# A change to a kernel

A Trainium2 kernel in Tile. Each change is traced through the code before it is run; then its result is given, and at the end why.

## The inputs

From the reference program:

~~~python
kernel_name = 'mk_sandwich_d1_jaxref_r2_320b6b'
_drawn_inputs = setup_inputs
def setup_inputs(seed: int=0):
    np.random.seed(seed)
    _w = jnp.asarray
    def _L0_attn_setup():
        import jax, jax.numpy as jnp
        import numpy as np
        D_MODEL = 512
        NUM_HEADS = 16
        HEAD_DIM = D_MODEL // NUM_HEADS
        ALPHA = 1.0
        key = jax.random.key(seed)
        ks = jax.random.split(key, 9)
        B, T, D = (2, 1024, D_MODEL)
        s = 1.0 / np.sqrt(D)
        inp = {'x': jax.random.normal(ks[0], (B, T, D), dtype=jnp.float32), 'Wq': jax.random.uniform(ks[1], (D, D), jnp.float32, -s, s), 'bq': jax.random.uniform(ks[2], (D,), jnp.float32, -s, s), 'Wk': jax.random.uniform(ks[3], (D, D), jnp.float32, -s, s), 'bk': jax.random.uniform(ks[4], (D,), jnp.float32, -s, s), 'Wv': jax.random.uniform(ks[5], (D, D), jnp.float32, -s, s), 'bv': jax.random.uniform(ks[6], (D,), jnp.float32, -s, s), 'Wo': jax.random.uniform(ks[7], (D, D), jnp.float32, -s, s), 'bo': jax.random.uniform(ks[8], (D,), jnp.float32, -s, s)}
        return inp
    _L0_attn_in = _L0_attn_setup()
    def _L0_ffn_setup():
        import jax, jax.numpy as jnp
        import numpy as np
        IN_FEATURES = 512
        ACT_BITS = 4
        def _hadamard(size: int) -> np.ndarray:
            h = np.array([[1.0]], dtype=np.float64)
            while h.shape[0] < size:
                h = np.block([[h, h], [h, -h]])
            return (h / np.sqrt(size)).astype(np.float32)
        def _quantize_activations(x, bits=ACT_BITS):
            pos = 2 ** (bits - 1) - 1
            neg = 2 ** (bits - 1)
            scale = jnp.clip(jnp.max(jnp.abs(jax.lax.stop_gradient(x)), axis=-1, keepdims=True), 1e-05) / pos
            q = jnp.clip(jnp.round(x / scale), -neg, pos) * scale
            return x + jax.lax.stop_gradient(q - x)
        def _ternary_quantize_ste(w):
            scale = jnp.clip(jnp.mean(jnp.abs(jax.lax.stop_gradient(w)), axis=1, keepdims=True), 1e-05)
            n = w / scale
            tern = jnp.where(n > 0.5, 1.0, jnp.where(n < -0.5, -1.0, 0.0))
            q = tern * scale
            return w + jax.lax.stop_gradient(q - w)
        key = jax.random.key(seed)
        k1, k2 = jax.random.split(key)
        x = jax.random.normal(k1, (8, 4096, IN_FEATURES), dtype=jnp.float32)
        bound = 1.0 / np.sqrt(IN_FEATURES)
        weight = jax.random.uniform(k2, (512, IN_FEATURES), dtype=jnp.float32, minval=-bound, maxval=bound)
        return {'x': x, 'weight': weight}
    _L0_ffn_in = _L0_ffn_setup()
    _d = {'L0_attn_x': _L0_attn_in['x'], 'L0_attn_Wq': _L0_attn_in['Wq'], 'L0_attn_bq': _L0_attn_in['bq'], 'L0_attn_Wk': _L0_attn_in['Wk'], 'L0_attn_bk': _L0_attn_in['bk'], 'L0_attn_Wv': _L0_attn_in['Wv'], 'L0_attn_bv': _L0_attn_in['bv'], 'L0_attn_Wo': _L0_attn_in['Wo'], 'L0_attn_bo': _L0_attn_in['bo'], 'L0_ffn_weight': _L0_ffn_in['weight']}
    _x0 = _d['L0_attn_x']
    _d['L0_attn_x'] = jax.random.normal(jax.random.fold_in(jax.random.key(seed), 1), (8, 1024, 512), dtype=_x0.dtype)
    del _x0
    return _d
def setup_inputs(seed=0):
    import zlib
    import numpy as np
    out = dict(_drawn_inputs(seed))
    spreads = {}
    factors = {}
    for name, (base, spread) in spreads.items():
        noise = np.random.default_rng([zlib.crc32(name.encode()), seed]).standard_normal(out[name].shape)
        drawn = base * np.exp(spread * noise) if base else spread * noise
        out[name] = jnp.asarray(drawn.astype(out[name].dtype))
    for name, factor in factors.items():
        out[name] = (out[name] * factor).astype(out[name].dtype)
    return out
~~~

## The kernel

This version passes the check below. Parts that the changes do not touch are left out, as marked.

~~~python
import math
from contextlib import ExitStack
import concourse.bass as bass
import concourse.tile as tile
from concourse import mybir
from concourse.masks import make_identity
from concourse._compat import with_exitstack
F32 = mybir.dt.float32
BF16 = mybir.dt.bfloat16
I32 = mybir.dt.int32
AF = mybir.ActivationFunctionType
ALU = mybir.AluOpType
AX = mybir.AxisListType
P = 128
B, T, D = 8, 1024, 512
H, HD = 16, 32
KD = D // P
CT = 512
NCHUNK = T // CT
TPC = CT // P
HPG = P // HD
NG = H // HPG
EPS = 1e-5
SCALE_MIN = 1e-5
QPOS = 7.0
MASKED = -3.0e38
ROUND = 12582912.0
ROOT_HD = math.sqrt(HD)
SLACK = 1.01
BAND_LIMIT = 12.5
NORM, REST = 4, 14
# ... lines 32 to 47 left out
):
    nc = tc.nc
    PSUM = bass.MemoryType.PSUM
    xf = x.rearrange("b t d -> (b t) d")
    of = out.rearrange("b t d -> (b t) d")
    const = ctx.enter_context(tc.tile_pool(name="const", bufs=1))
    ident = const.tile([P, P], F32, name="ident")
    make_identity(nc, ident)
    ident_bf = const.tile([P, P], BF16, name="ident_bf")
    nc.vector.tensor_copy(ident_bf, ident)
    neghalf = const.tile([P, TPC], F32, name="neghalf")
    nc.gpsimd.memset(neghalf, -0.5)
    round_col = const.tile([P, 1], F32, name="round_col")
    nc.gpsimd.memset(round_col, ROUND)
    half1 = const.tile([P, 1], F32, name="half1")
    nc.gpsimd.memset(half1, 0.5)
    ones = const.tile([P, P], F32, name="ones")
    nc.gpsimd.memset(ones, 1.0)
    decay_cols = const.tile([P, 2, 2], F32, name="decay_cols")
# ... lines 67 to 76 left out
    head_rows = const.tile([P, HD], BF16, name="head_rows")
# ... lines 78 to 80 left out
    bq_sb = const.tile([P, KD], F32, name="bq_sb")
    bk_sb = const.tile([P, KD], F32, name="bk_sb")
    bvT_sb = const.tile([P, KD], F32, name="bvT_sb")
    had_sb = const.tile([P, P], F32, name="had_sb")
    had0_sb = const.tile([P, P], F32, name="had0_sb")
    bqk_step = const.tile([P, 2, 2], F32, name="bqk_step")
    bo2 = const.tile([P, D], F32, name="bo2")
    allmax = const.tile([P, 1], F32, name="allmax")
    nc.gpsimd.memset(allmax, 0.0)
    ternT = const.tile([P, KD, D], BF16, name="ternT")
    wscale_row = const.tile([P, D], F32, name="wscale_row")
    def rstd_of(small, var, n, name):
        r = small.tile([P, n], F32, tag=f"rstd{n}", name=name)
        nc.gpsimd.tensor_scalar(r, var, EPS, None, ALU.add)
        nc.gpsimd.tensor_tensor(r, r, neghalf[:, :n], ALU.pow)
        return r
    def stats(small, src, name):
        st = small.tile([P, 6], F32, tag="st", name=f"st_{name}")
        mv = small.tile([P, 2], F32, tag="mv", name=f"mv_{name}")
        nc.vector.bn_stats(st, src)
        nc.vector.bn_aggr(mv, st)
        return mv
    def norm_in(pools, row0, xnT, t, name):
        xc = pools.row.tile([P, D], F32, tag="xc", name=f"xc_{name}", bufs=2)
# ... lines 105 to 108 left out
        xn = pools.row.tile([P, D], F32, tag="w", name=f"xn_{name}", bufs=1)
        nmr = pools.small.tile([P, 1], F32, tag="nmr", name=f"nmr_{name}")
# ... lines 111 to 114 left out
        pt = pools.ps_m.tile([P, KD, P], F32, tag="pm", name=f"xnT_ps_{name}")
# ... lines 116 to 119 left out
    def project(pools, name, lhs, rhs):
        ps = pools.ps_m.tile([P, D], F32, tag="pm", name=f"{name}_ps")
        for k in range(KD):
            nc.tensor.matmul(ps, lhs(k), rhs(k), start=(k == 0), stop=(k == KD - 1))
        return ps
    def project_qk(pools, which, w, bias_sb, dst, xnT, o, n):
        osl = slice(o * P, (o + 1) * P)
        ps = project(pools, f"{which}_{n}_{o}", lambda k: w[:, k, osl], lambda k: xnT[:, k, :])
        nc.scalar.activation(dst[:, o, :], ps, AF.Identity, bias=bias_sb[:, o : o + 1])
    def project_v(pools, w, v, xnT, t, n):
        tsl = slice(t * P, (t + 1) * P)
        ps = project(pools, f"v_{n}_{t}", lambda k: xnT[:, k, tsl], lambda k: w[:, k, :])
        nc.scalar.copy(v[:, t, :], ps)
    def rest(pools, n, row0, oT, warm=(0, 0, 0), last=False, made=None, homes=("wT", "qi")):
        row, small = pools.row, pools.small
        yield
        xr = row.tile([P, D], F32, tag="u3" if last else "xr", name=f"xr_{n}", bufs=1)
        nc.sync.dma_start(xr, xf[row0, :])
        if not made:
            ps = project(pools, f"o_{n}", oT, lambda k: wo_sb[:, k, :])
        yield
        if made:
            y = made()
        else:
            y = row.tile([P, D], F32, tag="y", name=f"y_{n}", bufs=2)
# ... lines 145 to 147 left out
        ca = small.tile([P, 1], F32, tag="ca", name=f"ca_{n}")
        nc.gpsimd.tensor_scalar(ca, mva[:, 0:1], ra, -1.0, ALU.mult, ALU.mult)
        yield
        x1 = row.tile([P, D], F32, tag="x1", name=f"x1_{n}", bufs=3)
        nc.vector.scalar_tensor_tensor(x1, y, ra, xr, ALU.mult, ALU.add)
        half = D // 2
        u = row.tile([P, D], F32, tag=homes[0], name=f"u_{n}", bufs=1)
# ... lines 155 to 157 left out
        w = row.tile([P, 2, 2, P], F32, tag="w", name=f"w_{n}", bufs=1)
# ... lines 159 to 161 left out
        pt = pools.ps_m.tile([P, KD, P], F32, tag="pm", name=f"wT_ps_{n}")
# ... lines 163 to 166 left out
        wT = row.tile([P, KD, P], F32, tag=homes[0], name=f"wT_{n}", bufs=1)
        nc.scalar.copy(wT, pt)
        yield
        xh = pools.ps_m.tile([P, D], F32, tag="pm", name=f"h_{n}_ps")
# ... lines 171 to 180 left out
        var = small.tile([P, 1], F32, tag="var", name=f"var_{n}")
# ... lines 182 to 184 left out
        rb = small.tile([P, 1], F32, tag="rstd1", name=f"rstd_b_{n}")
# ... lines 186 to 188 left out
        sc = small.tile([P, 1], F32, tag="sc", name=f"sc_{n}")
# ... lines 190 to 192 left out
        isc = small.tile([P, 1], F32, tag="isc", name=f"isc_{n}")
# ... lines 194 to 196 left out
        qf = row.tile([P, D], F32, tag=homes[0], name=f"qf_{n}", bufs=1)
        nc.scalar.activation(qf, xh, AF.Identity, bias=round_col, scale=isc)
        qi = row.tile([P, D], BF16, tag=homes[1], name=f"qi_{n}", bufs=1)
        nc.vector.tensor_scalar(qi, qf, ROUND, QPOS, ALU.subtract, ALU.min)
        yield
        pq = pools.ps_m.tile([P, KD, P], BF16, tag="pm", name=f"qiT_ps_{n}")
# ... lines 203 to 206 left out
        qiT = row.tile([P, KD, P], BF16, tag=homes[1], name=f"qiT_{n}", bufs=1)
# ... lines 208 to 211 left out
        y2 = row.tile(
# ... lines 213 to 218 left out
        cc = small.tile([P, 1], F32, tag="cc", name=f"cc_{n}")
        if last:
            nc.vector.tensor_scalar(mvc[:, 0:1], mvc[:, 0:1], -1.0, None, ALU.mult)
            nc.vector.scalar_tensor_tensor(cc, mvc[:, 0:1], rc, ca, ALU.mult, ALU.add)
            yield
            left, right = slice(0, half), slice(half, D)
            nc.scalar.activation(y2[:, right], y2[:, right], AF.Identity, bias=cc, scale=rc)
            nc.vector.tensor_scalar(y2[:, left], y2[:, left], rc, cc, ALU.mult, ALU.add)
            for cols in (left, right):
                nc.vector.tensor_tensor(y2[:, cols], y2[:, cols], x1[:, cols], ALU.add)
                nc.sync.dma_start(of[row0, cols], y2[:, cols])
            yield
            return
        nc.gpsimd.tensor_scalar(cc, mvc[:, 0:1], rc, -1.0, ALU.mult, ALU.mult)
        nc.gpsimd.tensor_tensor(cc, cc, ca, ALU.add)
        yield
        nc.scalar.activation(y2, y2, AF.Identity, bias=cc, scale=rc)
        nc.gpsimd.tensor_tensor(y2, y2, x1, ALU.add)
        nc.sync.dma_start(of[row0, :], y2)
        yield
    class Pools:
        pass
    class Banks:
        def __init__(self, pool):
            self.pool, self.turn, self.named = pool, 0, None
        def tile(self, shape, dtype, tag, name):
            at, self.named = self.turn if self.named is None else self.named, None
            self.turn = (at + 1) % 3
            return self.pool.tile(shape, dtype, tag=f"{tag}{at}", name=name)
    def band():
        es = ExitStack()
        pools = Pools()
        pools.row = es.enter_context(tc.tile_pool(name="row", bufs=2))
        pools.small = es.enter_context(tc.tile_pool(name="small", bufs=4))
        big = es.enter_context(tc.tile_pool(name="big", bufs=2))
        wts = es.enter_context(tc.tile_pool(name="wts", bufs=1))
        pools.ps_m = Banks(es.enter_context(tc.tile_pool(name="ps_m", bufs=1, space=PSUM)))
        ps_s = es.enter_context(tc.tile_pool(name="ps_s", bufs=1, space=PSUM))
        ps_a = es.enter_context(tc.tile_pool(name="ps_a", bufs=1, space=PSUM))
        small, row = pools.small, pools.row
        class Chunk:
            def __init__(self, at):
                self.at = at
                self.b, self.c = divmod(at, NCHUNK)
                self.n = f"{self.b}_{self.c}"
                self.made = [None, None]
        def norm_tile(ch, t):
            if t == 0:
                ch.xnT = big.tile([P, KD, CT], F32, tag="xnT", name=f"xnT_{ch.n}")
            r0 = ch.b * T + ch.c * CT + t * P
            return norm_in(pools, slice(r0, r0 + P), ch.xnT, t, f"{ch.n}_{t}")
        def norms_of(ch, which, srcs):
            ps = pools.ps_m.tile([P, CT], F32, tag="pm", name=f"n{which}_{ch.n}")
            for g, sq in enumerate(srcs):
                nc.tensor.matmul(
                    ps[g * HD : (g + 1) * HD, :], head_rows, sq, start=True, stop=True
                )
            return ps
        def largest_of(ch, which, ps):
            m = small.tile([P, 1], F32, tag=f"m{which}", name=f"m{which}_{ch.n}")
            nc.vector.tensor_reduce(m, ps, AX.X, ALU.max)
            return m
        def squares(ch, which, src):
            sq = row.tile([P, KD, CT], BF16, tag="sq", name=f"sq{which}_{ch.n}", bufs=1)
            for o in range(0, KD, 2):
                nc.scalar.activation(sq[:, o : o + 2, :], src[:, o : o + 2, :], AF.Square)
            return [sq[:, o, :] for o in range(KD)]
        HB = 2
        HW = HB * P
        class Weight:
            def __init__(self, w, name):
                self.w, self.name = w, name
                self.a11, self.a12 = w[:, :HB, :HW], w[:, HB:, :HW]
                self.a21, self.a22 = w[:, :HB, HW:], w[:, HB:, HW:]
            def combine(self):
                made = []
                for i in (1, 2, 4):
                    made.append(wts.tile([P, HB, HW], F32, name=f"{self.name}_s{i}"))
                s1, s2, s4 = made
                nc.gpsimd.tensor_tensor(s1, self.a21, self.a22, ALU.add)
                nc.gpsimd.tensor_tensor(s2, s1, self.a11, ALU.subtract)
                nc.gpsimd.tensor_tensor(s4, self.a12, s2, ALU.subtract)
                self.parts = {1: self.a11, 2: self.a12, 3: s4, 5: s1, 6: s2}
            def replace(self, engine=nc.gpsimd):
                engine.tensor_tensor(self.a21, self.a11, self.a21, ALU.subtract)
                engine.tensor_scalar(self.a22, self.a22, -1.0, None, ALU.mult)
                self.parts.update({4: self.a22, 7: self.a21})
        class Projections:
            ORDER = (1, 2, 6, 7, 5, 4, 3)
            def __init__(self, ch, before):
                self.ch, self.before, self.done, self.undrained = ch, before, 0, []
                x = ch.xnT
                self.parts = {1: x[:, :HB, :HW], 2: x[:, HB:, :HW], 3: x[:, HB:, HW:]}
                ch.qT = big.tile([P, KD, CT], F32, tag="qT", name=f"qT_{ch.n}")
                ch.kT = big.tile([P, KD, CT], F32, tag="kT", name=f"kT_{ch.n}")
                ch.v = big.tile([P, TPC, D], F32, tag="v", name=f"v_{ch.n}")
            def combine(self, which, engine=nc.gpsimd):
                x = self.ch.xnT
                b11, b12 = x[:, :HB, :HW], x[:, :HB, HW:]
                b21, b22 = x[:, HB:, :HW], x[:, HB:, HW:]
                if which == 0:
                    t = big.tile([P, KD, HB, HW], F32, tag="T", name=f"T_{self.ch.n}", bufs=1)
                    self.t = t
                    engine.tensor_tensor(t[:, 0], b12, b11, ALU.subtract)
                    engine.tensor_tensor(t[:, 1], b22, t[:, 0], ALU.subtract)
                    self.parts.update({5: t[:, 0], 6: t[:, 1]})
                elif which == 1:
                    engine.tensor_tensor(self.t[:, 2], b22, b12, ALU.subtract)
                    self.parts[7] = self.t[:, 2]
                else:
                    engine.tensor_tensor(self.t[:, 3], self.t[:, 1], b21, ALU.subtract)
                    self.parts[4] = self.t[:, 3]
            def product(self):
                kind, at = divmod(self.done, len(self.ORDER))
                self.done += 1
                which = self.ORDER[at]
                name = f"{'qkv'[kind]}{which}_{ch.n}"
                w, x = weights[kind].parts[which], self.parts[which]
                ps = pools.ps_m.tile([P, HB, HW], F32, tag="pm", name=f"{name}_ps")
                for o in range(HB):
                    osl = slice(o * P, (o + 1) * P)
                    for i in range(HB):
                        a, b = (x, w) if kind == 2 else (w, x)
                        nc.tensor.matmul(
                            ps[:, o, :], a[:, i, osl], b[:, i, :], start=(i == 0), stop=(i == HB - 1)
                        )
                self.undrained.append((kind, which, ps, name))
            def drain(self):
                ch = self.ch
                kind, which, ps, name = self.undrained.pop(0)
                dst = (ch.qT, ch.kT, ch.v)[kind]
                lo, hi = slice(0, HB), slice(HB, KD)
                left, right = slice(0, HW), slice(HW, 2 * HW)
                c11, c22 = dst[:, lo, left], dst[:, hi, right]
                c12, c21 = dst[:, lo, right], dst[:, hi, left]
                if kind == 2:
                    c12, c21 = c21, c12
                if which == 1:
                    self.u = row.tile([P, HB, HW], F32, tag="u2", name=f"u2_{name}", bufs=1)
                    if kind == 2:
                        nc.scalar.copy(self.u, ps)
                    else:
                        for o in range(HB):
                            nc.scalar.activation(
                                self.u[:, o, :],
                                ps[:, o, :],
                                AF.Identity,
                                bias=(bq_sb, bk_sb)[kind][:, o : o + 1],
                            )
                elif which == 2:
                    nc.vector.tensor_tensor(c11, ps, self.u, ALU.add)
                elif which == 6:
                    nc.vector.tensor_tensor(self.u, ps, self.u, ALU.add)
                elif which == 7:
                    self.u3 = row.tile([P, HB, HW], F32, tag="u3", name=f"u3_{name}", bufs=1)
                    if kind == 2:
                        nc.vector.tensor_tensor(self.u3, ps, self.u, ALU.add)
                    else:
                        for o in range(HB):
                            nc.vector.scalar_tensor_tensor(
                                self.u3[:, o, :],
                                ps[:, o, :],
                                bqk_step[:, kind, o : o + 1],
                                self.u[:, o, :],
                                ALU.add,
                                ALU.add,
                            )
                elif which == 5:
                    nc.vector.tensor_tensor(c22, ps, self.u3, ALU.add)
                    nc.vector.tensor_tensor(self.u, ps, self.u, ALU.add)
                elif which == 4:
                    nc.vector.tensor_tensor(c21, ps, self.u3, ALU.add)
                else:
                    nc.vector.tensor_tensor(c12, ps, self.u, ALU.add)
            def square(self):
                ch = self.ch
                self.sq = squares(ch, "k", ch.kT) if self.done >= 14 else squares(ch, "q", ch.qT)
            def bound(self):
                self.which = "q" if self.done < 14 else "k"
                self.norms = norms_of(self.ch, self.which, self.sq)
            def largest(self):
                if self.which == "q":
                    self.ch.mq = largest_of(self.ch, "q", self.norms)
                else:
                    self.ch.mk = largest_of(self.ch, "k", self.norms)
                    self.multiply()
            def multiply(self):
                ch, before = self.ch, self.before
                if ch.c:
                    mk = small.tile([P, 1], F32, tag="mkb", name=f"mkb_{ch.n}")
                    nc.vector.tensor_tensor(mk, ch.mk, before.mk, ALU.max)
                    mb = small.tile([P, 1], F32, tag="mb", name=f"mb_{ch.n}")
# ... lines 411 to 415 left out
                m2 = small.tile([P, 1], F32, tag="m2", name=f"m2_{ch.n}")
                nc.vector.tensor_tensor(m2, ch.mq, mk, ALU.mult)
                self.diag = diagonal(m2, ch.n)
            def shift(self, engine=nc.gpsimd):
                ch = self.ch
                shift = small.tile([P, 1], F32, tag="shift", name=f"shift_{ch.n}")
                nc.gpsimd.tensor_tensor(shift, spread_max(self.diag, ch.n), half1, ALU.pow)
                engine.tensor_scalar(shift, shift, -SLACK, -0.5, ALU.mult, ALU.add)
                engine.tensor_scalar(shift, shift, ROUND, None, ALU.add)
                engine.tensor_scalar(shift, shift, ROUND, None, ALU.subtract)
                ch.bias = small.tile([P, 2, 2], F32, tag="bias", name=f"bias_{ch.n}")
                engine.tensor_scalar(ch.bias, decay_cols, shift, None, ALU.add)
        class Output:
            def __init__(self, ch, half):
                x = ch.oT[half]
                self.n = f"{ch.n}_{half}"
                self.b11, self.b12 = x[:, :HB, :P], x[:, :HB, P:]
                self.b21, self.b22 = x[:, HB:, :P], x[:, HB:, P:]
                self.y = [None, None]
                ch.made[half] = self
            def combine(self, which):
                if which == 0:
                    self.t0 = row.tile([P, HB, P], F32, tag="t0", name=f"t0_{self.n}", bufs=1)
                    nc.gpsimd.tensor_tensor(self.t0, self.b12, self.b11, ALU.subtract)
                elif which == 1:
                    self.t1 = row.tile([P, HB, P], F32, tag="t1", name=f"t1_{self.n}", bufs=1)
                    nc.gpsimd.tensor_tensor(self.t1, self.b22, self.t0, ALU.subtract)
                    nc.gpsimd.tensor_tensor(self.b12, self.b22, self.b12, ALU.subtract)
                    self.parts = {
                        1: self.b11, 2: self.b21, 3: self.b22, 5: self.t0, 6: self.t1, 7: self.b12,
                    }
                else:
                    nc.vector.tensor_tensor(self.b21, self.t1, self.b21, ALU.subtract)
                    self.parts[4] = self.b21
            def products(self, *which):
                name = "_".join(map(str, which))
                ps = pools.ps_m.tile([P, 2, HW], F32, tag="pm", name=f"o{name}_{self.n}_ps")
                for at, i in enumerate(which):
                    for k in range(HB):
                        nc.tensor.matmul(
                            ps[:, at, :],
                            self.parts[i][:, k, :],
                            wo.parts[i][:, k, :],
                            start=(k == 0),
                            stop=(k == HB - 1),
                        )
                self.ps = {i: ps[:, at, :] for at, i in enumerate(which)}
            def drain(self, which):
                ps = self.ps[which]
                left, right = slice(0, HW), slice(HW, D)
                add = nc.vector.tensor_tensor
                if which in (2, 5):
                    tt = which // 5
                    self.y[tt] = row.tile(
                        [P, D], F32, tag="y", name=f"y_{self.n}_{tt}", bufs=2
                    )
                if which == 1:
                    self.u = row.tile([P, HW], F32, tag="ou", name=f"ou_{self.n}", bufs=1)
# ... lines 474 to 476 left out
                elif which == 6:
                    add(self.u, ps, self.u, ALU.add)
                    self.u3 = row.tile([P, HW], F32, tag="ou3", name=f"ou3_{self.n}", bufs=1)
# ... lines 480 to 489 left out
        def diagonal(col, n):
            diag = row.tile([P, P], F32, tag="diag", name=f"diag_{n}", bufs=1)
            nc.vector.tensor_scalar(diag, ident, col, None, ALU.mult)
            return diag
        def spread_max(diag, n):
            ps = pools.ps_m.tile([P, P], F32, tag="pm", name=f"m_ps_{n}")
            nc.tensor.matmul(ps, ones, diag, start=True, stop=True)
            m = small.tile([P, 1], F32, tag="spread", name=f"spread_{n}")
            nc.vector.tensor_reduce(m, ps, AX.X, ALU.max)
            return m
        class Unit:
            def __init__(self, ch, before, u):
                self.ch, self.before = ch, before
                self.half, self.g = divmod(u, NG)
                self.oT = ch.oT[self.half]
                self.n = f"{ch.n}_{self.half}_{self.g}"
                self.first = ch.c == 0 and self.half == 0
                self.both = None
            def keys(self, which):
                m = 2 * self.half + which
                return (self.before, TPC - 1) if m < 0 else (self.ch, m)
            PARTS = ((0, 0, 2 * P, P), (-1, 0, P, 0), (1, P, P, 3 * P))
            HALF = P // 2
            HALVES = (
                (0, 0, 0, 3), (0, 1, 1, 3), (1, 0, 2, 2), (-1, 1, 0, 2), (-1, 0, 0, 1), (1, 1, 3, 1),
            )
            def parts(self):
                return [p for p in self.PARTS if not (self.first and p[0] < 0)]
            def scores(self):
                ch, g = self.ch, self.g
                q0 = 2 * self.half * P
                hp = self.HALF
                column = {which: sc - qc for which, qc, _, sc in self.PARTS}
                for which, half, first, count in self.HALVES:
                    if self.first and which < 0:
                        continue
                    kc, at = self.keys(which)
                    k0, c0, c1 = at * P + half * hp, first * hp, (first + count) * hp
                    for hh in range(HPG):
                        hsl = slice(hh * HD, (hh + 1) * HD)
                        nc.tensor.matmul(
                            s[half * hp : (half + 1) * hp, hh, column[which] + c0 : column[which] + c1],
                            kc.kT[hsl, g, k0 : k0 + hp],
                            ch.qT[hsl, g, q0 + c0 : q0 + c1],
                            start=True,
                            stop=True,
                            skip_group_check=True,
                        )
                pr = big.tile([P, HPG, 2, 2, P], F32, tag="pr", name=f"pr_{self.n}")
                s5 = s.rearrange("p h (r o c) -> p h r o c", r=2, o=2)
                for own in range(2):
                    r0 = 1 if self.first and not own else 0
                    for h in range(2):
                        cols = slice(h * P // 2, (h + 1) * P // 2)
                        nc.scalar.activation(
                            pr[:, :, r0:, own, cols],
                            s5[:, :, r0:, own, cols],
                            AF.Exp,
                            bias=ch.bias[:, own, h : h + 1],
                        )
                self.pr = pr
            def mask(self):
                own = self.pr[:, :, :, 1, :]
                nc.gpsimd.affine_select(
                    out=own,
                    in_=own,
                    compare_op=ALU.is_ge,
                    fill=0.0,
                    base=0,
                    pattern=[[0, HPG], [0, 2], [1, P]],
                    channel_multiplier=-1,
                )
            def add_keys(self, engine=nc.gpsimd):
                self.both = big.tile([P, HPG, 2, P], F32, tag="both", name=f"both_{self.n}", bufs=1)
                pr, r0 = self.pr, 1 if self.first else 0
                engine.tensor_tensor(
                    self.both[:, :, r0:], pr[:, :, r0:, 0, :], pr[:, :, r0:, 1, :], ALU.add
                )
                if self.first:
                    nc.gpsimd.tensor_copy(self.both[:, :, 0], pr[:, :, 0, 1, :])
            def values(self):
                av = ps_a.tile([P, 2, 2 * P], F32, tag="av", name=f"av_{self.n}")
# ... lines 572 to 599 left out
            def divide(self):
                av = self.av
                nblk = 2 * P // HD
                st = row.tile([P, nblk, HD], F32, tag="st", name=f"sumT_{self.n}", bufs=1)
                nc.vector.transpose(st.rearrange("p b c -> p (b c)"), av[:, 1, :])
                rc = small.tile([P, nblk], F32, tag="rc", name=f"rc_{self.n}")
                nc.vector.reciprocal(rc, st[:, :, 0])
                rn = row.tile([P, nblk, HD], F32, tag="st", name=f"rn_{self.n}", bufs=1)
                nc.vector.transpose(rn, rc.unsqueeze(2).to_broadcast([P, nblk, HD]))
                nc.vector.tensor_tensor(
                    self.oT[:, self.g, :], av[:, 0, :], rn.rearrange("p b c -> p (b c)"), ALU.mult
                )
        s = ps_s.tile([P, HPG, 4 * P], F32, name="s")
# ... lines 613 to 615 left out
        WARM = {1: (24, 2, 6), 2: (0, 2, 6), 3: (8, 2, 4), 4: (8, 2, 0), 5: (8, 2, 0)}
        LEFT = TPC + 2
        def start_rest(ch, t):
            left = TPC * (len(chunks) - ch.at) - t
            half, tt = divmod(t, 2)
            oT = ch.oT[half]
            r0 = ch.b * T + ch.c * CT + t * P
            return rest(
                pools,
                f"{ch.n}_{t}",
                slice(r0, r0 + P),
                lambda k: oT[:, k, tt * P : (tt + 1) * P],
                WARM.get(left, (0, 0, 0)),
# ... lines 629 to 632 left out
        def bank(at):
            pools.ps_m.named = at
        x0 = big.tile([P, TPC, D], F32, tag="pr", name="x0")
# ... lines 636 to 639 left out
            next(g)
        wq_sb, wk_sb, wv_sb, wf_sb = load_weights(wts, big)
        weights = [Weight(w, n) for w, n in ((wq_sb, "wq"), (wk_sb, "wk"), (wv_sb, "wv"))]
        wo = Weight(wo_sb, "wo")
        warm = ps_a.tile([P, 2, 2 * P], F32, tag="av", name="warm")
        for i in range(16):
            nc.tensor.matmul(warm[:, 0, :P], ones, ones, start=True, stop=True)
        ch = chunks[0]
        ch.xnT = big.tile([P, KD, CT], F32, tag="xnT", name=f"xnT_{ch.n}")
        first = Projections(ch, None)
        made = []
        def made_of(t):
            mv = stats(small, x0[:, t, :], f"x0_{t}")
            made.append((mv, rstd_of(small, mv[:, 1:2], 1, f"rstd_x0_{t}")))
        def normalised(t):
            mv, r = made[t]
            xn = row.tile([P, D], F32, tag="x1", name=f"xn_{ch.n}_{t}", bufs=3)
            nc.vector.tensor_scalar(xn, x0[:, t, :], mv[:, 0:1], r, ALU.subtract, ALU.mult)
            made[t] = xn
        def transposed(t):
            pt = pools.ps_m.tile([P, KD, P], F32, tag="pm", name=f"xnT_ps_{ch.n}_{t}")
            for k in range(KD):
                nc.tensor.transpose(pt[:, k, :], made[t][:, k * P : (k + 1) * P], ident)
            nc.scalar.copy(ch.xnT[:, :, t * P : (t + 1) * P], pt)
        def squares_of(dst, blocks, cols):
            nc.scalar.activation(dst[:, blocks, cols], ch.qT[:, blocks, cols], AF.Square)
        made_of(0)
        made_of(1)
        normalised(0)
        made_of(2)
        normalised(1)
        made_of(3)
        normalised(2)
        transposed(0)
        prep = prepare(pools, wf_sb)
        def go(*which):
            for t in which:
                next(ahead_norms[t])
        for t in range(TPC):
            if t == 0:
                go(0, 1)
            elif t == 1:
                go(0, 2)
            elif t == 3:
                go(1, 3, 2)
            project_v(pools, wv_sb, ch.v, ch.xnT, t, ch.n)
            if t == 0:
                transposed(1)
                normalised(3)
                transposed(2)
                weights[1].combine()
            elif t == 1:
                transposed(3)
                prepare_q(wq_sb)
                weights[1].replace()
                nc.gpsimd.tensor_tensor(bqk_step[:, 0], bq_sb[:, HB:], bq_sb[:, :HB], ALU.subtract)
                nc.gpsimd.tensor_tensor(bqk_step[:, 1], bk_sb[:, HB:], bk_sb[:, :HB], ALU.subtract)
            elif t == 2:
                go(0)
                for kind in range(3):
                    first.combine(kind, nc.vector)
            else:
                weights[0].combine()
                weights[0].replace()
                next(prep)
        kinds = len(Projections.ORDER)
        first.done = kinds
        for i in range(kinds):
            first.product()
            first.drain()
            if i in (0, 2, 4):
                go((1, 2, 3)[i // 2])
            elif i in (1, 3):
                go((2, 3)[i // 2])
            next(prep)
        sqk = squares(ch, "k", ch.kT)
        first.done = 0
        sqq = row.tile([P, KD, CT], BF16, tag="sq", name=f"sqq_{ch.n}", bufs=1)
        for i in range(kinds):
            first.product()
            first.drain()
            if i == 1:
                ch.mk = largest_of(ch, "k", norms_of(ch, "k", sqk))
            elif i == 4:
                squares_of(sqq, slice(0, HB), slice(0, HW))
            elif i == 5:
                squares_of(sqq, slice(HB, KD), slice(0, CT))
            if i == 0:
                next(prep)
        squares_of(sqq, slice(0, HB), slice(HW, CT))
        weights[2].combine()
        weights[2].replace()
        bank(1)
        next(prep)
        bank(2)
        next(prep)
        bank(1)
        ch.mq = largest_of(ch, "q", norms_of(ch, "q", [sqq[:, o, :] for o in range(KD)]))
        first.multiply()
        bank(0)
        next(prep)
        bank(2)
        go(3)
        bank(1)
        first.shift(nc.vector)
        next(prep)
        def steps(gen, count):
            for _ in range(count):
                if gen is not None:
                    next(gen)
        def ahead(gens):
            held = None
            for g in gens:
                next(g)
                if held:
                    yield held
                held = g
            yield held
            while True:
                yield None
        norms_due = ahead(norm_tile(ch, t) for ch in chunks[2:] for t in range(TPC))
        rests_due = ahead(start_rest(ch, t) for ch in chunks for t in range(TPC))
        held, one, two = 0, 1, 2
        unit = None
        rest_a = rest_b = None
        for at, ch in enumerate(chunks[:-1]):
            before = chunks[at - 1] if ch.c else None
            nxt = chunks[at + 1]
            proj = Projections(nxt, ch if nxt.c else None)
            ch.oT = [
                big.tile([P, NG, 2 * P], F32, tag="oT", name=f"oT_{ch.n}_{half}")
                for half in range(2)
            ]
            for u in range(0, 2 * NG, 2):
                pair = u % NG == 0
                out = chunks[at - 1 if u == 0 else at].made[1 if u == 0 else 0] if pair else None
                if at == u == 0:
                    norm = next(norms_due)
                    steps(norm, 1)
                new = Unit(ch, before, u)
                new.scores()
                if at == u == 0:
                    proj.combine(0, nc.vector)
                if unit:
                    unit.values()
                    unit.divide()
                if out:
                    out.combine(1)
                unit = new
                steps(rest_a, 1)
                unit.mask()
                unit.add_keys()
                bank(one)
                proj.product()
                proj.drain()
                if u >= 4:
                    proj.square()
                if at or u:
                    norm = next(norms_due)
                    steps(norm, 1)
                bank(two)
                proj.product()
                proj.drain()
                rest_b = rest_a
                bank(held)
                steps(rest_b, 1)
                steps(norm, 1)
                if u == 0:
                    if at:
                        proj.combine(0)
                    proj.combine(1)
                rest_a = next(rests_due) if at or u >= 4 else None
                bank(one)
                if out:
                    out.products(1, 2)
                    steps(rest_a, 1)
                    out.drain(1)
                    out.drain(2)
                    bank(held)
                    steps(rest_b, 1)
                    out.combine(2)
                    steps(rest_b, 1)
                    bank(two)
                    out.products(6, 7)
                    out.drain(6)
                    out.drain(7)
                    bank(one)
                    out.products(4, 5)
                    out.drain(4)
                    steps(rest_a, 1)
                    out.drain(5)
                    bank(held)
                    steps(norm, 1)
                    bank(two)
                    out.products(3)
                    out.drain(3)
                else:
                    if not pair:
                        proj.product()
                        proj.drain()
                    steps(rest_a, 1)
                    bank(two)
                    steps(rest_b, 1)
                    if pair:
                        bank(held)
                        steps(norm, 1)
                    steps(rest_a, 1)
                new = Unit(ch, before, u + 1)
                new.scores()
                if u >= 4:
                    bank(held)
                    proj.bound()
                late = at == 0 and u < NG
                if not late:
                    unit.values()
                if u >= 4:
                    held, one, two = one, two, held
                bank(held)
                proj.product()
                if late:
                    unit.values()
                if not out:
                    steps(rest_b, 1)
                if u >= 4:
                    proj.largest()
                new.mask()
                if not pair:
                    bank(one)
                    steps(norm, 1)
                steps(rest_a, 1)
                proj.drain()
                new.add_keys()
                steps(rest_b, 1)
                if u < 6:
                    unit.divide()
                bank(two)
                if not pair:
                    proj.product()
                    proj.drain()
                if u == 6:
                    unit.divide()
                unit = new
                if u == 6:
                    bank(held)
                    steps(rest_a, 1)
                    bank(one)
                    proj.product()
                    bank(two)
                    proj.shift()
                    proj.drain()
                    bank(held)
                    proj.product()
                    proj.drain()
                    bank(two)
                    held, two = two, held
                elif pair:
                    steps(rest_a, 1)
                    bank(one)
                    proj.product()
                    proj.drain()
                    bank(two)
                    held, one, two = two, held, one
                else:
                    bank(one)
                    steps(rest_a, 1)
                    bank(held)
                    proj.product()
                    proj.drain()
                    bank(one)
                    held, one, two = one, two, held
                steps(rest_a, 1)
                steps(rest_b, 1)
                steps(rest_a, 2)
                if u == 0:
                    proj.combine(2)
                if not pair and (at, u) < (len(chunks) - 2, 6):
                    Output(ch, u // NG).combine(0)
                if at == 0 and u == 0:
                    wo.combine()
                elif at == 0 and u == 2:
                    wo.replace()
                    nc.gpsimd.tensor_tensor(bo2[:, HW:], bo2[:, HW:], bo2[:, :HW], ALU.subtract)
                elif at == len(chunks) - 2 and u == 4:
                    nc.sync.dma_start(wo_sb, woT.rearrange("(k p) d -> p k d", p=P))
                    nc.gpsimd.tensor_tensor(bo2[:, HW:], bo2[:, HW:], bo2[:, :HW], ALU.add)
        ch, before = chunks[-1], chunks[-2]
        ch.oT = [
            big.tile([P, NG, 2 * P], F32, tag="oT", name=f"oT_{ch.n}_{half}") for half in range(2)
        ]
        new = Unit(ch, before, 0)
        new.scores()
        unit.values()
        unit.divide()
        unit = new
        steps(rest_a, 1)
        new = Unit(ch, before, 1)
        new.scores()
        unit.mask()
        rest_b, rest_a = rest_a, next(rests_due)
        bank(held)
        steps(rest_b, 1)
        bank(one)
        steps(rest_a, 1)
        bank(two)
        steps(rest_b, 1)
        steps(rest_a, 1)
        unit.values()
        steps(rest_b, 1)
        new.mask()
        unit.divide()
        unit = new
        for u in range(2, 2 * NG, 2):
            late, rest_b, rest_a = rest_b, rest_a, next(rests_due)
# ... lines 953 to 958 left out
            unit.mask()
            bank(held)
            steps(rest_b, 1)
            bank(one)
# ... lines 963 to 971 left out
            steps(late, 1)
            bank(held)
            steps(rest_b, 1)
            unit.values()
# ... lines 976 to 982 left out
            elif u == 4:
                bank(held)
                okm = spread_max(diag, "all")
                nc.vector.tensor_scalar(ok, okm, (BAND_LIMIT / SLACK) ** 2, None, ALU.is_le)
# ... lines 987 to 994 left out
        for step in order.split():
            if step[1:]:
                bank((held, one, two)[int(step[1:])])
            next(tails[step[0]])
        es.close()
    def general():
        es = ExitStack()
        pools = Pools()
        pools.row = es.enter_context(tc.tile_pool(name="g_row", bufs=2))
        pools.small = es.enter_context(tc.tile_pool(name="g_small", bufs=4))
        big = es.enter_context(tc.tile_pool(name="g_big", bufs=2))
        pools.ps_m = es.enter_context(tc.tile_pool(name="g_ps_m", bufs=3, space=PSUM))
        ps_s = es.enter_context(tc.tile_pool(name="g_ps_s", bufs=2, space=PSUM))
        ps_a = es.enter_context(tc.tile_pool(name="g_ps_a", bufs=1, space=PSUM))
        small, row = pools.small, pools.row
        gw = es.enter_context(tc.tile_pool(name="g_w", bufs=1))
# ... lines 1011 to 1014 left out
        decay = big.tile([P, T], F32, name="decay", bufs=1)
# ... lines 1016 to 1031 left out
        def attention(ib, qT, kTs, vs):
            nb = ib + 1
            width = nb * P
            qsl = slice((ib % TPC) * P, (ib % TPC + 1) * P)
            sums = small.tile([P, H], F32, tag="sums", name=f"g_sums_{ib}")
            av = ps_a.tile([P, NG, P], F32, tag="av", name=f"g_av_{ib}")
            for g in range(NG):
                prs = []
                mx = small.tile([P, HPG], F32, tag="mx", name=f"g_mx_{ib}_{g}")
                for hh in range(HPG):
                    hsl = slice(hh * HD, (hh + 1) * HD)
                    s = ps_s.tile([P, T], F32, tag="s", name=f"g_s_{ib}_{g}_{hh}")
                    for c in range(ib // TPC + 1):
                        w = min(CT, width - c * CT)
                        nc.tensor.matmul(
                            s[:, c * CT : c * CT + w],
                            qT[hsl, g, qsl],
                            kTs[c][hsl, g, :w],
# ... lines 1050 to 1052 left out
                    pr = row.tile([P, T], F32, tag="pr", name=f"g_pr_{ib}_{g}_{hh}", bufs=5)
# ... lines 1054 to 1074 left out
                for jb in range(nb):
                    pt = pools.ps_m.tile([P, HPG, P], F32, tag="pm", name=f"g_pT_ps_{ib}_{g}_{jb}")
                    for hh in range(HPG):
                        nc.tensor.transpose(pt[:, hh, :], prs[hh][:, jb * P : (jb + 1) * P], ident)
                    prT = row.tile([P, HPG, P], F32, tag="prT", name=f"g_prT_{ib}_{g}_{jb}", bufs=3)
# ... lines 1080 to 1090 left out
            rsw = row.tile([P, H, HD], F32, tag="rsw", name=f"g_rsw_{ib}", bufs=1)
            nc.vector.tensor_copy(rsw, sums.unsqueeze(2).to_broadcast([P, H, HD]))
            rp = pools.ps_m.tile([P, NG, P], F32, tag="pm", name=f"g_rp_{ib}")
# ... lines 1094 to 1101 left out
            rn = row.tile([P, NG, P], F32, tag="rn", name=f"g_rn_{ib}", bufs=1)
            nc.scalar.copy(rn, rp)
            oT = row.tile([P, NG, P], F32, tag="oT", name=f"g_oT_{ib}", bufs=2)
            nc.vector.tensor_tensor(oT, av, rn, ALU.mult)
            return oT
        with tc.For_i(0, B, 1) as b:
            kTs, vs = [], []
            for c in range(NCHUNK):
                n = f"g_{c}"
                xnT = big.tile([P, KD, CT], F32, tag="xnT", name=f"xnT_{n}", bufs=1)
                for t in range(TPC):
                    row0 = bass.ds(b * T + (c * CT + t * P), P)
                    for _ in norm_in(pools, row0, xnT, t, f"{n}_{t}"):
                        pass
                qT = big.tile([P, KD, CT], F32, tag="qT", name=f"qT_{n}", bufs=1)
                kT = big.tile([P, KD, CT], F32, tag="kT", name=f"kT_{n}")
                v = big.tile([P, TPC, D], F32, tag="v", name=f"v_{n}")
# ... lines 1119 to 1133 left out
    def load_weight(w, name, dma, pool, tag=None, whole=True):
        s = pool.tile([P, KD, D], F32, name=name, **({"tag": tag} if tag else {}))
        if whole:
            dma.dma_start(s, w.rearrange("(k p) d -> p k d", p=P))
            return s
        for k in range(KD):
            dma.dma_start(s[:, k, :], w[k * P : (k + 1) * P, :])
        return s
    wo_sb = const.tile([P, KD, D], F32, name="wo_sb")
    def load_weights(wts, big):
        wv_sb = load_weight(wvT, "wv_sb", nc.scalar, wts, whole=False)
        nc.scalar.dma_start(bk_sb, bk)
        nc.scalar.dma_start(bq_sb, bq)
        wk_sb = load_weight(wkT, "wk_sb", nc.sync, wts)
        wq_sb = load_weight(wqT, "wq_sb", nc.sync, wts)
        wf_sb = load_weight(wf, "wf_sb", nc.sync, big, "pr")
        nc.sync.dma_start(wo_sb, woT.rearrange("(k p) d -> p k d", p=P))
        nc.sync.dma_start(bvT_sb, bv.rearrange("(k p) -> p k", p=P))
        nc.sync.dma_start(bo2, bo.partition_broadcast(P))
        nc.sync.dma_start(had_sb, had[0:P, 0:P])
        return wq_sb, wk_sb, wv_sb, wf_sb
    def prepare_q(wq_sb, bias=True):
        for k in range(KD):
            nc.scalar.mul(wq_sb[:, k, :], wq_sb[:, k, :], 1.0 / ROOT_HD)
        if bias:
            nc.gpsimd.tensor_scalar(bq_sb, bq_sb, 1.0 / ROOT_HD, None, ALU.mult)
    def prepare(pools, wf_sb):
        row, w = pools.row, wf_sb
        ws = const.tile([P, KD], F32, name="wscale")
        below = row.tile([P, D], F32, tag="y", name="absolute", bufs=2)
# ... lines 1164 to 1166 left out
        hi = const.tile([P, KD], F32, name="wscale_hi")
        lo = const.tile([P, KD], F32, name="wscale_lo")
        nc.vector.tensor_scalar(hi, ws, 0.5, None, ALU.mult)
        nc.vector.tensor_scalar(lo, ws, -0.5, None, ALU.mult)
        diag = row.tile([P, KD, P], F32, tag="xr", name="wdiag", bufs=1)
        belows, terns = {}, {}
        yield
        def less(k):
            below = row.tile([P, D], F32, tag="y", name=f"below_{k}", bufs=2)
            nc.vector.tensor_scalar(below, w[:, k, :], lo[:, k : k + 1], None, ALU.is_lt)
            belows[k] = below
        def ternary(k):
            tern = row.tile([P, D], BF16, tag=("qi", "st")[k % 2], name=f"tern_{k}", bufs=1)
            nc.vector.scalar_tensor_tensor(
                tern, w[:, k, :], hi[:, k : k + 1], belows[k], ALU.is_gt, ALU.subtract
            )
            nc.vector.tensor_scalar(
                diag[:, k, :], ident, ws[:, k : k + 1], 1.0 / QPOS, ALU.mult, ALU.mult
            )
            terns[k] = tern
        def transposed(k):
            pt = pools.ps_m.tile([P, KD, P], BF16, tag="pm", name=f"ternT_ps_{k}")
            for i in range(KD):
                nc.tensor.transpose(pt[:, i, :], terns[k][:, i * P : (i + 1) * P], ident_bf)
            nc.vector.tensor_copy(ternT[:, :, k * P : (k + 1) * P], pt)
# ... lines 1192 to 1206 left out
        bvw = row.tile([P, D], F32, tag="wT", name="bvw", bufs=1)
        nc.gpsimd.tensor_scalar(bvw, wo_sb[:, 0, :], bvT_sb[:, 0:1], None, ALU.mult)
        for k in range(1, KD):
            more = row.tile([P, D], F32, tag="y2", name=f"bvw_{k}", bufs=2)
# ... lines 1211 to 1217 left out
        pr = pools.ps_m.tile([P, D], F32, tag="pm", name="wscale_ps")
# ... lines 1219 to 1221 left out
        ps = pools.ps_m.tile([P, D], F32, tag="pm", name="bo2_ps")
# ... lines 1223 to 1225 left out
        pt = pools.ps_m.tile([P, 2, KD, P], BF16, tag="pm", name="ternT_ps_2")
# ... lines 1227 to 1235 left out
    ok = const.tile([P, 1], I32, name="ok")
# ... lines 1237 to 1241 left out
def _hadamard(size):
    import numpy as np
    h = np.array([[1.0]], dtype=np.float64)
    while h.shape[0] < size:
        h = np.block([[h, h], [h, -h]])
    return (h / np.sqrt(size)).astype(np.float32)
def kernel(**inputs):
# ... lines 1249 to 1267 left out
    for name, a in given.items():
        a = np.ascontiguousarray(a)
        arrays[f"in_{name}"] = a
        args.append(
            nc.dram_tensor(f"in_{name}", a.shape, mybir.dt.from_np(a.dtype), kind="ExternalInput").ap()
        )
    args.append(nc.dram_tensor("out_0", (B, T, D), F32, kind="ExternalOutput").ap())
# ... lines 1275 to 1279 left out
~~~

## The check

Each version is built for the chip and then run in the instruction-level simulator with its race detector on. The run must end, and the outputs must be finite and agree with the reference within bounds. A version can fail by a data race, a semaphore race, a deadlock, NaN or inf, wrong values, a read of memory that it has not written, or a refusal by the build. The simulator fills memory that was never written with NaN and refuses most reads of bytes that still belong to an earlier tile. Tile gives a tile its slot at its first write; tiles of one tag take their slots in the order in which the code first writes them, while other ready work may be reordered; a deadlock over slots is found when the kernel is built.

## Change 1, to the kernel above

~~~diff
--- before.py
+++ after.py
@@ -304,7 +304,7 @@
                 engine.tensor_scalar(self.a22, self.a22, -1.0, None, ALU.mult)
                 self.parts.update({4: self.a22, 7: self.a21})
         class Projections:
-            ORDER = (1, 2, 6, 7, 5, 4, 3)
+            ORDER = (1, 2, 6, 7, 5, 3, 4)
             def __init__(self, ch, before):
                 self.ch, self.before, self.done, self.undrained = ch, before, 0, []
                 x = ch.xnT
@@ -723,10 +723,10 @@
             elif i == 4:
                 squares_of(sqq, slice(0, HB), slice(0, HW))
             elif i == 5:
-                squares_of(sqq, slice(HB, KD), slice(0, CT))
+                squares_of(sqq, slice(0, KD), slice(HW, CT))
             if i == 0:
                 next(prep)
-        squares_of(sqq, slice(0, HB), slice(HW, CT))
+        squares_of(sqq, slice(HB, KD), slice(0, HW))
         weights[2].combine()
         weights[2].replace()
         bank(1)
@@ -840,9 +840,6 @@
                     steps(rest_a, 1)
                     bank(two)
                     steps(rest_b, 1)
-                    if pair:
-                        bank(held)
-                        steps(norm, 1)
                     steps(rest_a, 1)
                 new = Unit(ch, before, u + 1)
                 new.scores()
@@ -863,7 +860,7 @@
                 if u >= 4:
                     proj.largest()
                 new.mask()
-                if not pair:
+                if not out:
                     bank(one)
                     steps(norm, 1)
                 steps(rest_a, 1)
~~~

### Trace

1. The hunks, in order.
   - Hunk 1: `Projections.ORDER` swaps its last two entries. It touches the drain order into `qT`, `kT` and `v`, and tags `u2` and `u3`.
   - Hunk 2: the square taken at `i == 5` and the one after the loop cover other quadrants of `ch.qT` and `sqq`.
   - Hunk 3: in the branch without `out`, a `bank(held)` and one `steps(norm, 1)` go.
   - Hunk 4: the later norm step is guarded by `not out` instead of `not pair`, on bank `one`.

2. Hunk 1, operands. Does product 3, now at index 5, have its inputs? `self.parts = {1: ..., 2: ..., 3: x[:, HB:, HW:]}` is set in `__init__`. The weight side is `3: s4`, set in `combine`. For chunk 0, `weights[1].combine()` runs at t=0 and `weights[0].combine()` at t=3, before either product loop. Part 4 is only used later than before, so its `combine(2)` and `replace()` are still earlier.

3. Hunk 1, arithmetic. In `drain`, index 4 (which 5) writes `c22 = ps + u3`, then `u = ps + u`. Which 3 reads `u` after that update and writes `c12`; which 4 reads `u3` and writes `c21`. Neither changes `u` or `u3`, so they commute. For kind 2 the swap `c12, c21 = c21, c12` is made at each drain and does not depend on order.

4. Tags `u2` and `u3`, `bufs=1`. Could a later tile precede the last reader? The next kind's `u` is first written at index 7, after its last reader at index 5. The next `u3` is first written at index 10, after which 4 at index 6. The writing order keeps every reader ahead of its successor, so no slot cycle appears.

5. Product counts per chunk: u=0 has 4 (1, 2, 6, 7). u=2 has 6, indices 4 to 9. u=4 has 4, and u=6 has 7; the total is 21. `combine(2)` comes at the end of u=0, ahead of index 6. At u=4 `proj.square()` runs with `done` 11, after all seven q drains; at u=6 `done` is 15, after all seven k drains. Thus no consumer inside the main loop sits between indices 5 and 6.

6. Hunk 2. The q loop runs with `done = 0`, so kind 0 has no swap.
   - i=1 writes `c11` (low, left).
   - i=4 writes `c22` (high, right), and the square takes low, left, already written.
   - i=5 is now which 3 and writes `c12` (low, right). The new square reads `slice(0, KD), slice(HW, CT)`, that is `c12` plus `c22`: both written.
   - i=6 writes `c21` (high, left); the final square reads `slice(HB, KD), slice(0, HW)`.

   The union is 4 blocks by 512 columns of `sqq`, each once, before `norms_of(ch, "q", ...)`. The operands are SBUF to SBUF on ScalarE, plain `Square` activations, as before.

7. Hunks 3 and 4: which trips change? If `pair` is false, `out` is None, and the later step still runs. If `pair` and `out` hold, the branch with `out.products` keeps its own norm step and `not out` skips the later one. A pair without `out` needs `made[...]` None: at=0, u=0 reads `chunks[-1].made[1]`. At u=4 `made[0]` was set by `Output(ch, 0)` after u=2; at later u=0 `made[1]` was set after u=6. The condition `(at, u) < (len(chunks) - 2, 6)` fails only for the last loop chunk, after which no loop trip follows. Only at=0, u=0 moves, and every trip keeps three norm steps.

8. That trip, with held, one, two = 0, 1, 2. P1 goes to bank 1 and is drained; P2 goes to bank 2 and is drained. `bank(two)` is left named, but `bank(held)` overrides it before P3, which takes bank 0. Then `bank(one)` and the norm step, then `proj.drain()` of P3, then `bank(one)` and P4. `norm_in` is partly left out, so where its yields stand is not shown. If the moved step makes `pt`, it takes bank 1 behind drained P1, and P4 follows `pt`.

9. Could P3, undrained in bank 0, block that step? If `pt` is in bank 1 the two share no slot. The Trainium skill's PSUM page makes a TensorE write and another engine's access to one bank and quadrant a collision; here `pt` and P4 are successive tiles of one tag, `pm1`, so the slot release orders them.

10. SBUF side of the moved step. `xnT` of chunk 2 takes the slot of chunk 0, whose readers were issued in the preamble; `proj` reads chunk 1's. `xn` in tag `w` has no competing `rest` yet, since `rest_a` is None until u=4. The next `xc` comes at u=2, after the step. `values` is partly left out, but its printed tile is `av`, in another pool.

11. The riskiest new access is the early read of `qT` right columns at i=5, closed by `ORDER` placing which 3 there and the `else` drain writing `c12`. The moved norm step is closed by P1's drain before bank 1 is reused. No fault was met; the forecast is that the version passes, with the hidden yields of `norm_in` as the remaining doubt.

Verdict before the run: it passes the check (chance of passing: 93 in 100).

### Result

The version passed the check. It also gave the right result on a Trainium2 chip.

## Why change 1 passed

A near version read memory that it had not written, or went out of bounds:

~~~text
RuntimeError: Attempt to read data for sbuf tensor qT_0_0_171 (id: 35) accessed memory that's partially uninitialized
~~~

From that version to this one:

~~~diff
--- before.py
+++ after.py
@@ -724,8 +724,8 @@
                 squares_of(sqq, slice(0, HB), slice(0, HW))
             elif i == 5:
-                squares_of(sqq, slice(HB, KD), slice(0, CT))
+                squares_of(sqq, slice(0, KD), slice(HW, CT))
             if i == 0:
                 next(prep)
-        squares_of(sqq, slice(0, HB), slice(HW, CT))
+        squares_of(sqq, slice(HB, KD), slice(0, HW))
         weights[2].combine()
         weights[2].replace()
@@ -841,7 +841,4 @@
                     bank(two)
                     steps(rest_b, 1)
-                    if pair:
-                        bank(held)
-                        steps(norm, 1)
                     steps(rest_a, 1)
                 new = Unit(ch, before, u + 1)
@@ -864,5 +861,5 @@
                     proj.largest()
                 new.mask()
-                if not pair:
+                if not out:
                     bank(one)
                     steps(norm, 1)
~~~

The change drains product 3 before product 4. In the q loop of the preamble, `c12` (low blocks, right columns) is therefore written at index 5 and `c21` (high blocks, left columns) only at index 6. The place that could most easily break is the square taken at `i == 5`, which reads `ch.qT` in the middle of the drains.

The line that keeps it right is `squares_of(sqq, slice(0, KD), slice(HW, CT))`. It reads the right columns only, which are `c12` and `c22`, drained at indices 5 and 4. The left columns of the high blocks wait for `squares_of(sqq, slice(HB, KD), slice(0, HW))` after the loop. The rule comes from the code and the message: a read like this `Square`'s must follow the write of every byte it covers.

The near version's square read `slice(HB, KD), slice(0, CT)`. With the swapped `ORDER`, which is not among its differing lines, this takes in `c21` one product too early. The message names `qT_0_0_171` as partially uninitialized, which fits chunk 0's `qT` with `c21` unwritten. In the kernel before the change, product 4 at index 5 protected the same line.

The moved norm step changes only the first trip and runs in bank `one`, whose first product is already drained.

The trace in hindsight. The forecast was right. Step 6 decided it: it lists which quadrant each index writes and finds both quadrants read at `i == 5` already drained. Step 11 names that same read as the riskiest. The recount holds: 4, 6, 4 and 7 products make 21; `done` is 11 and 15 at the two `proj.square()` calls; the three squares cover `sqq` once. Steps 8 and 10 rest partly on `norm_in`, whose yields are left out, as the trace says. The pass settles that the moved norm step met no slot cycle when the kernel was built and no race in the simulator, and the correct chip run agrees.

To carry over. When a change reorders the products that fill the quadrants of a tile, list which quadrant each index writes and check every consumer placed inside that loop, because a read that was covered before may now come one drain too early.
